# A change to a kernel

A Trainium2 kernel in raw Bass. Each change is traced through the code before it is run; then its result is given, and at the end why.

## The inputs

From the reference program:

~~~python
kernel_name = 'mk_conv_preact_d1_conv_nchw128_r4_7ad01b'
~~~

The reference program's inputs, by name, type and shape:

~~~text
x: float32 [32, 32, 110, 110]
L0_conv_conv_w: float32 [1, 32, 7, 7]
L0_conv_conv_b: float32 [1]
L0_conv_bn_g: float32 [1]
L0_conv_bn_b: float32 [1]
L0_conv_bn_m: float32 [1]
L0_conv_bn_v: float32 [1]
L0_conv_w_qkv: float32 [96, 32]
L0_conv_b_qkv: float32 [96]
L0_conv_w_o: float32 [32, 32]
L0_conv_b_o: float32 [32]
L0_conv_ln1_g: float32 [32]
L0_conv_ln1_b: float32 [32]
L0_conv_w1: float32 [64, 32]
L0_conv_b1: float32 [64]
L0_conv_w2: float32 [32, 64]
L0_conv_b2: float32 [32]
L0_conv_ln2_g: float32 [32]
L0_conv_ln2_b: float32 [32]
~~~

## The kernel

This version passes the check below. Parts that the changes do not touch are left out, as marked.

~~~python
import concourse.bass as bass
from concourse import mybir
from contextlib import ExitStack
def preact_conv_token_attention(
    nc, x, conv_w, conv_b, bn_g, bn_b, bn_m, bn_v, w_qkvT, b_qkv, w_oT, b_o, ln1_g, ln1_b,
    w1T, b1, w2T, b2, ln2_g, ln2_b, pos, const, out,
):
    f32, bf16, fp16, u32 = mybir.dt.float32, mybir.dt.bfloat16, mybir.dt.float16, mybir.dt.uint32
    ALU, ACT, AX = mybir.AluOpType, mybir.ActivationFunctionType, mybir.AxisListType.X
    B, C, H, _ = x.shape
    HW = H * H
    NB = 128 // C
    G = B // NB
    NH, HD = 8, C // 8
    K, HALF = 192, 96
    KS, DIL = 7, 5
    U = 30
    RQ, BLKS, BW = 30, 6, 5 * H
    XI, RT, RING = 4, 7, 40
    IW = RQ * H
    OUT_T, CUT = 11, (3 * H, 2 * H)
    FCH, FL = 32, 379
    PADDED = FCH * FL
# ... lines 24 to 30 stand in the diff
    imp_flat = [nc.dram_tensor(f"imp_flat{n}", [NB * PADDED, 1], f32).ap() for n in range(2)]
    parts_dram = nc.dram_tensor("parts_dram", [G, 3, NB, 120, H], bf16).ap()
    ctx = ExitStack()
    with ctx:
        def sb(name, shape, dt=f32):
            return ctx.enter_context(nc.sbuf_tensor(name, shape, dt))
        def pb(name, shape, dt=f32):
            return ctx.enter_context(nc.psum_tensor(name, shape, dt))
        counted = {}
        def raised(name, per=1, step=1):
            s = ctx.enter_context(nc.semaphore(name))
            counted[s.name] = per, step
            return s
        def upto(s, g, k=None):
            per, step = counted[s.name]
            return step * (per * g + (per if k is None else k + 1))
        NCONST = const.shape[1]
        cst = sb("cst", [128, NCONST])
        at = [0]
        def take(p, n):
            v = cst[0:p, at[0]:at[0] + n]
            at[0] += n
            return v
# ... lines 54 to 60 stand in the diff
        row_cols = take(H, 2)
        first_chunk = take(128, NB)
# ... lines 63 to 72 stand in the diff
        wv = sb("wv", [128, 128])
        wo = sb("wo", [128, 128])
        w1 = sb("w1", [128, 2, 128])
        w2 = sb("w2", [128, 64])
        qk_bias = sb("qk_bias", [128, 2])
        b1_col = sb("b1_col", [128, 1])
        rep = sb("rep", [HALF, 7, NB, C])
        bn = sb("bn", [H, 8])
        eps_col = sb("eps_col", [128, 2])
        X = sb("X", [128, XI, IW])
        xt = sb("xt", [112, 4, 512])
        rt = sb("rt", [112, RT, 512])
        imp_b = sb("imp_b", [128, 2 * IW], bf16)
        wgt = sb("wgt", [128, 2, 4 * H])
        res = sb("res", [128, RING * H])
        stats = sb("stats", [128, 28, 6])
        mom = sb("mom", [128, G * NB, 6])
        cvr = sb("cvr", [KS * OUT_T, 2, CW])
        y7 = sb("y7", [H, NB, KS, H])
        yy = sb("yy", [H, NB, H])
        ge = sb("ge", [H, NB, H])
# ... lines 94 to 101 stand in the diff
        eq = sb("eq", [H, NB, H], bf16)
        cg = sb("cg", [H, NB, H], bf16)
        ce = sb("ce", [H, NB, H])
        tot = sb("tot", [H, 8])
        off = sb("off", [H, 16])
        startend = sb("startend", [H, 2 * NB])
        cs = sb("cs", [H, NB, 112], bf16)
        hot_a = sb("hot_a", [H, NB, K], bf16)
        hot = sb("hot", [H, NB, K], bf16)
        im = ce
        parts = sb("parts", [H, 3, NB, H], bf16)
        col = sb("col", [HALF, 8])
        pixf = sb("pixf", [HALF, 3, 8])
        idx = sb("idx", [HALF, 2, 3, 8], u32)
        tok_x = sb("tok_x", [HALF, 2, 8, C])
        tok_pos = sb("tok_pos", [HALF, 8, C])
        tok_imp = sb("tok_imp", [HALF, 8])
        diag = sb("diag", [C, 256])
        tok2 = [sb(f"tok{n}", [HALF, 8, C]) for n in range(2)]
        tok_t = sb("tok_t", [128, K])
        q_t = sb("q_t", [128, K])
        k_t = sb("k_t", [128, K])
        vpad = sb("vpad", [HALF, 2, NB * NH + 3, 8])
        qm = sb("qm", [128, NH, K])
        pr = sb("pr", [HALF, 2, NH, K])
# ... lines 127 to 131 left out
        act_t = sb("act_t", [128, K])
        hid = sb("hid", [128, 2, K])
# ... lines 134 to 137 left out
        cv = pb("cv", [128, 512])
        xb = pb("xb", [128, 512])
        tr = pb("tr", [128, 512])
        ib = pb("ib", [128, 512])
        sc = pb("sc", [128, 2, 512])
        pp = pb("pp", [128, 512])
        ms = pb("ms", [128, 512])
        COUNT, OFFS, TOTS, THR = 440, 468, 476, 484
        cst_in = raised("cst_in", 1, 16)
        ready = raised("ready", 1, 16)
        w_in = raised("w_in", 1, 64)
        dve_set = raised("dve_set", 3)
        bn_rstd = raised("bn_rstd")
        x_in = [raised(f"x_in{i}", 1, 64) for i in range(XI)]
        x_pad = raised("x_pad", 1)
        xt_tr = raised("xt_tr", U)
        xt_cp = raised("xt_cp", U)
        tab_w = [raised(f"tab_w{i}", 1, 16) for i in range(4)]
        var_ok = raised("var_ok", NB)
        rstd_ok = raised("rstd_ok", NB)
        xn_ok = raised("xn_ok", 3 * NB)
        conv_ok = raised("conv_ok", 16)
        cv_cp = raised("cv_cp", 16)
        cv_w = [raised(f"cv_w{i}", NB, 16) for i in range(2)]
        y7_in = [raised(f"y7_in{b}", 1, 32) for b in range(NB)]
        y_ok = raised("y_ok", NB)
        gelu_ok = raised("gelu_ok")
        imp_ok = raised("imp_ok", 2)
# ... lines 166 to 171 stand in the diff
        tsel_ok = raised("tsel_ok")
        tb_ok = raised("tb_ok")
        tot_ok = raised("tot_ok")
        off_ok = raised("off_ok")
        hot_ok = raised("hot_ok")
        pick_ok = raised("pick_ok")
        im_ok = raised("im_ok")
        part_ok = raised("part_ok")
        parts_w = raised("parts_w", 1, 16)
        idx_ok = raised("idx_ok")
        tok_in = raised("tok_in", 1, 24 * 16)
        diag_ok = raised("diag_ok")
        rep_ok = raised("rep_ok")
        tok_ok = raised("tok_ok")
        tokt_ok = raised("tokt_ok")
        tokt_cp = raised("tokt_cp")
        qkv_ok = raised("qkv_ok")
        qk_cp = raised("qk_cp", 2)
        v_cp = raised("v_cp")
        qm_ok = raised("qm_ok", 4 * NB)
        s_ok = raised("s_ok", 32)
        least_ok = raised("least_ok", 32)
        e_ok = raised("e_ok", 32)
# ... lines 195 to 202 left out
        wo_ok = raised("wo_ok")
        v1_ok = raised("v1_ok")
        r1_ok = raised("r1_ok")
        t1_ok = raised("t1_ok")
        t1_tr = raised("t1_tr")
        t1_cp = raised("t1_cp")
        h_ok = raised("h_ok")
        h_cp = raised("h_cp")
        ff_ok = raised("ff_ok")
        v2_ok = raised("v2_ok")
        r2_ok = raised("r2_ok")
        t2_ok = raised("t2_ok")
        scat = raised("scat", 1, 8 * 16)
        rt_in = [raised(f"rt_in{i}", 1, 16) for i in range(RT)]
        ib_in = [raised(f"ib_in{i}", 2, 48) for i in range(2)]
        pad_w = raised("pad_w", 1, 64)
        rt_tr = raised("rt_tr", U)
        ib_ok = raised("ib_ok", U)
        wgt_ok = raised("wgt_ok", U)
        res_ok = raised("res_ok", U)
        fin_ok = raised("fin_ok", U)
        out_w = [raised(f"out_w{i}", 1, 64) for i in range(4)]
        own = {e: ctx.enter_context(nc.semaphore(f"own_{e}")) for e in ("dve", "act", "pool")}
# ... lines 226 to 233 stand in the diff
        SLOTS = range(INTO, U * G + BACK + 1)
        TWO_BANKS = next(g for g in range(G + 1) if U * g + BACK > U * (G - 1) + INTO + U - 1)
        def back_bank(g, u):
            return xb if g >= TWO_BANKS and u % 2 else tr
        def at(slot, first, n=1):
            g, k = (slot - first) // U, (slot - first) % U
            return [(g, k)] if k < n and 0 <= g < G else []
        def images(slot, first, n=1):
            return [(g, b, slot - first - U * g - BASE[b]) for g in range(G) for b in range(NB)
                    if 0 <= slot - first - U * g - BASE[b] < n]
        score_at, turn_at, value_at, mask_at = {}, {}, {}, {}
        for v, at0 in enumerate((0, 5, 12, 17)):
            for d, ks in enumerate(((0, 1), (2,), (3, 4), (5,), (6, 7))):
                score_at[at0 + d] = [8 * v + k for k in ks]
            for d, ks in enumerate(((0, 1), (2,), (3,), (4, 5), (6, 7))):
                turn_at[at0 + 3 + d] = [8 * v + k for k in ks]
            for d in range(4):
                value_at[at0 + 6 + d] = (2 * v + d // 2, d % 2)
                if v:
                    mask_at[at0 - 2 + d] = 4 * v + d
        rounds = [[] for _ in range(U)]
        round_end = {}
        for b in range(NB):
# ... lines 257 to 286 left out
        def _(sp):
# ... lines 288 to 314 left out
            sp.dma_start(conv_rows[:, KS * OUT_T * CW:CBLK], zrow[0:2 * NB, 0:CBLK - KS * OUT_T * CW]).then_inc(pad_w, 16)
# ... lines 316 to 329 left out
            def imp_parts_in(g, b):
# ... lines 331 to 335 left out
                elif g:
# ... lines 337 to 347 left out
            def round_out(g, r):
# ... lines 349 to 352 left out
                sp.dma_start(conv_rows[2 * b + q, 0:KS * OUT_T * CW].rearrange("(p x) -> p x", x=CW), cvr[:, q, :]
                             ).then_inc(cv_w[q], 16)
            def taps_in(g, b):
# ... lines 356 to 361 left out
                for q in range(2):
                    taps = conv_rows[2 * b + q].rearrange("(k x) -> k x", k=KS)[:, 0:55 * (H + 15)]
                    sp.dma_start(y7[55 * q:55 * q + 55, b], taps.rearrange("k (p r) -> p k r", r=H + 15)[:, :, 0:H]
# ... lines 365 to 371 left out
            def flat_load(g):
                sp.wait_ge(imp_w, upto(imp_w, g))
                sp.wait_ge(pad_w, upto(pad_w, 0))
                if g:
                    sp.wait_ge(cnt_ok, upto(cnt_ok, g - 1))
                sp.dma_start(flat[:], imp_flat[g % 2].rearrange("(p f) o -> p (f o)", f=FL)).then_inc(flat_in, 16)
# ... lines 378 to 385 left out
            for s in SLOTS:
# ... lines 387 to 413 left out
                for g, n in at(s, IMP_IN):
                    imp_load(g)
                for g, n in at(s, PARTS_OUT):
# ... lines 417 to 421 left out
        def _(pe):
            mm = nc.tensor.matmul
            def unit_in(g, u):
                n = U * g + u
                for b in range(NB):
                    if (RQ * b) // 4 == u:
                        m = NB * g + b
                        pe.wait_ge(x_in[m % XI], upto(x_in[m % XI], m // XI))
                if g == 0 and u >= 2:
                    pe.wait_ge(xt_cp, upto(xt_cp, 0, n - 2))
                elif g:
                    pe.wait_ge(xt_cp, upto(xt_cp, 0, n - 1))
                if u == 0:
                    pe.wait_ge(x_pad, upto(x_pad, 0))
                bank = tr if g == 0 and u % 2 else xb
                for r in range(4):
                    b, k = divmod(4 * u + r, RQ)
                    last = nc.tensor.transpose(bank[0:H, 128 * r:128 * r + 128], X[:, (NB * g + b) % XI, H * k:H * k + H], ident)
                last.then_inc(xt_tr, 1)
            def conv_part(g, r, first, last_z):
                b, q, half = r // 4, r // 2 % 2, r % 2
                m = NB * g + b
                if first == 0:
                    if r:
                        pe.wait_ge(cv_cp, upto(cv_cp, g, r - 1))
                    elif g:
                        pe.wait_ge(cv_cp, upto(cv_cp, g - 1))
                for z in range(first, last_z):
# ... lines 450 to 456 stand in the diff
            searched, backed, backed_xb = [], [], []
            sc_read, pp_read, ms_read = ([], []), [], []
            def count(g, k):
# ... lines 460 to 466 stand in the diff
                bank = back_bank(g, u)
                if bank is tr:
                    for value in backed[-1:]:
                        pe.wait_ge(res_ok, value)
                    for value in searched[-1:]:
                        pe.wait_ge(small_rd, value)
                    backed.append(upto(res_ok, g, u))
                else:
                    pe.wait_ge(xt_cp, upto(xt_cp, G - 1))
                    for value in backed_xb[-1:]:
                        pe.wait_ge(res_ok, value)
                    backed_xb.append(upto(res_ok, g, u))
                pe.wait_ge(rt_in[n % RT], upto(rt_in[n % RT], n // RT))
                for r in range(4):
                    last = nc.tensor.transpose(bank[:, H * r:H * r + H], rt[0:H, n % RT, 128 * r:128 * r + 128], ident[0:H, 0:H])
                last.then_inc(rt_tr, 1)
            def spread(g, u):
                for b in range(NB):
                    if (RQ * b) // 4 == u:
                        pe.wait_ge(ib_in[b % 2], upto(ib_in[b % 2], g, b // 2))
                if u:
                    pe.wait_ge(wgt_ok, upto(wgt_ok, g, u - 1))
                elif g:
                    pe.wait_ge(wgt_ok, upto(wgt_ok, g - 1))
                at0 = 4 * H * u % (2 * IW)
                mm(ib[:, 0:4 * H], bones[:], imp_b[:, at0:at0 + 4 * H], start=True, stop=True).then_inc(ib_ok, 1)
            def thresholds(g):
                for value in backed[-1:]:
                    pe.wait_ge(res_ok, value)
                searched.append(upto(small_rd, g, TOPK_STEPS))
                pe.wait_ge(tsel_ok, upto(tsel_ok, g))
                mm(tr[0:H, THR:THR + NB], ones[:, 0:H], tsel[:], start=True, stop=True).then_inc(tb_ok, 1)
            def offsets(g):
                for value in backed[-1:]:
                    pe.wait_ge(res_ok, value)
                searched.append(upto(small_rd, g))
                pe.wait_ge(tot_ok, upto(tot_ok, g))
                mm(tr[0:H, OFFS:OFFS + 8], tri, tot[:], start=True, stop=True)
                mm(tr[0:H, TOTS:TOTS + 8], ones[0:H, 0:H], tot[:], start=True, stop=True).then_inc(off_ok, 1)
            def pick(g):
# ... lines 507 to 511 left out
                for half in range(2):
                    for b in range(NB):
                        last = mm(sc[0:HALF, half, 112 * b:112 * b + 112], hot[:, b, HALF * half:HALF * half + HALF],
                                  cs[:, b, :], start=True, stop=True)
                last.then_inc(pick_ok, 1)
            def moments_spread(g):
# ... lines 518 to 521 left out
                mm(pp[0:HALF, 0:256], ones[0:C, 0:HALF], diag[:], start=True, stop=True).then_inc(rep_ok, 1)
# ... lines 523 to 529 left out
            def project(g):
# ... lines 531 to 538 left out
                mm(sc[:, 0, 0:K], wq[:], tok_t[:], start=True, stop=True)
                mm(sc[:, 1, 0:K], wk[:], tok_t[:], start=True, stop=True)
                for half in range(2):
                    last = mm(ms[0:HALF, 128 * half:128 * half + 128], tok_t[:, HALF * half:HALF * half + HALF], wv[:],
                              start=True, stop=True)
                last.then_inc(qkv_ok, 1)
            def scores(g, k):
# ... lines 546 to 553 left out
                for h in range(2):
                    last = mm(sc[0:HALF, k % 2, K * h:K * h + K], qm[:, 2 * pair + h, HALF * half:HALF * half + HALF],
# ... lines 556 to 568 left out
            def values(g, unit):
# ... lines 570 to 576 left out
                for hh in range(2):
                    for kh in range(2):
                        for q in range(4):
                            h = 4 * hh + q
                            last = mm(ms[32 * q:32 * q + 32, HALF * hh:HALF * hh + HALF], vpad[:, kh, NH * b + h:NH * b + h + 4, :].rearrange("p h d -> p (h d)"),
# ... lines 582 to 596 left out
            def mix_out(g):
                pe.wait_ge(oa_cp, upto(oa_cp, g))
                ms_read.append((v1_ok, upto(v1_ok, g)))
                for half in range(2):
                    last = mm(ms[0:HALF, 128 * half:128 * half + 128], act_t[:, HALF * half:HALF * half + HALF], wo[:],
# ... lines 602 to 611 left out
            def feed_in(g):
# ... lines 613 to 616 left out
                for pair in range(2):
                    last = mm(sc[:, 1, K * pair:K * pair + K], w1[:, pair, :], act_t[:], start=True, stop=True)
                last.then_inc(h_ok, 1)
            def feed_last(g):
                pe.wait_ge(h_cp, upto(h_cp, g))
                ms_read.append((v2_ok, upto(v2_ok, g)))
                for half in range(2):
                    for pair in range(2):
                        last = mm(ms[0:HALF, 128 * half + 64 * pair:128 * half + 64 * pair + 64],
# ... lines 626 to 628 left out
            for s in SLOTS:
# ... lines 630 to 651 left out
                for g, n in at(s, MASKS):
                    thresholds(g)
                for g, n in at(s, RANKS):
# ... lines 655 to 672 left out
                for g, n in at(s, SEARCH, TOPK_STEPS):
                    count(g, n)
                for g, n in at(s, 0, U):
                    for part in rounds[n][1:2]:
                        conv_part(g, part[0], part[1], part[2])
                for g, n in at(s, SCORES, U):
                    if n in value_at:
                        (values_turn if value_at[n][1] else values)(g, value_at[n][0])
                for g, n in at(s, PICK):
                    pick(g)
                for g, n in at(s, MIX):
                    mix(g)
        @block.scalar
        def _(act):
            mine = [0]
            A = nc.scalar.activation
            def link(ins):
                mine[0] += 1
                ins.then_inc(own["act"], 1)
                act.wait_ge(own["act"], mine[0])
            def unit_in(g, u):
                n = U * g + u
                act.wait_ge(xt_tr, upto(xt_tr, g, u))
                if n >= 4:
                    act.wait_ge(tab_w[n % 4], upto(tab_w[n % 4], n // 4 - 1))
                else:
# ... lines 699 to 704 stand in the diff
                if half == 0 and (g or b):
                    act.wait_ge(cv_w[q], upto(cv_w[q], 0, NB * g + b - 1))
                rows = cvr[:, q, :].rearrange("p (r j) -> p r j", j=H + 15)[:, 3 * half:5 if half else 3, 15:H + 15]
                nc.scalar.copy(rows, cv[0:KS * OUT_T, 0:CUT[half]].rearrange("p (r j) -> p r j", j=H)).then_inc(cv_cp, 1)
            def importance(g):
                act.wait_ge(y_ok, upto(y_ok, g))
                link(A(ge[:].rearrange("p b j -> p (b j)"), yy[:].rearrange("p b j -> p (b j)"), ACT.Gelu,
                       scale=bn[:, 5:6], bias=bn[:, 6:7]))
                A(ge[:], ge[:], ACT.Exp, scale=-1.0).then_inc(gelu_ok, 1)
            def unit_back(g, u):
                n = U * g + u
                act.wait_ge(ib_ok, upto(ib_ok, g, u))
                if n >= 2:
                    act.wait_ge(res_ok, upto(res_ok, 0, n - 2))
                for b, at0, w in spans(u):
                    last = A(wgt[:, n % 2, at0:at0 + w], ib[:, at0:at0 + w], ACT.Identity, scale=mom[:, NB * g + b, 2:3],
                             bias=eps_col[:, 1:2])
                last.then_inc(wgt_ok, 1)
            def embed(g):
                act.wait_ge(tokt_ok, upto(tokt_ok, g))
                nc.scalar.copy(tok_t[:], pp[:, 0:K]).then_inc(tokt_cp, 1)
            def project(g):
                act.wait_ge(qkv_ok, upto(qkv_ok, g))
# ... lines 728 to 730 left out
                A(q_t[:], sc[:, 0, 0:K], ACT.Identity, scale=-HD ** -0.5, bias=qk_bias[:, 0:1]).then_inc(qk_cp, 1)
                A(k_t[:], sc[:, 1, 0:K], ACT.Identity, bias=qk_bias[:, 1:2]).then_inc(qk_cp, 1)
            def exps(g, k):
# ... lines 734 to 737 left out
                elif pair == 0 and g:
                    act.wait_ge(pt_tr, upto(pt_tr, g - 1))
                for h in range(2):
                    last = A(pr[:, unit % 2, 2 * pair + h, :], sc[0:HALF, k % 2, K * h:K * h + K], ACT.Exp,
                             scale=-1.0, bias=least[:, k % 2, h:h + 1])
                last.then_inc(e_ok, 1)
            def turn(g, k):
# ... lines 745 to 748 left out
                elif k % 4 == 0 and g:
# ... lines 750 to 752 left out
            def values(g, unit):
# ... lines 754 to 756 left out
                elif g:
                    act.wait_ge(ot_tr, upto(ot_tr, g - 1))
                nc.scalar.copy(o_t[:], ms[:, 0:2 * HALF].rearrange("p (a q) -> p a q", a=2)).then_inc(ot_cp, 1)
            def mix(g):
                act.wait_ge(oa_tr, upto(oa_tr, g))
                nc.scalar.copy(act_t[:], ms[:, 256:256 + K]).then_inc(oa_cp, 1)
            def feed(g):
                act.wait_ge(t1_tr, upto(t1_tr, g))
                nc.scalar.copy(act_t[:], ms[:, 256:256 + K]).then_inc(t1_cp, 1)
            def feed_in(g):
                act.wait_ge(h_ok, upto(h_ok, g))
                A(hid[:].rearrange("p a q -> p (a q)"), sc[:, 1, 0:2 * K], ACT.Relu, bias=b1_col[:]).then_inc(h_cp, 1)
            for m in range(1, XI):
                for s in range(4):
                    load_x(act, m, s)
            for s in SLOTS:
                if s == 24:
                    act.wait_ge(ready, 16 * NL)
                    link(nc.scalar.mul(qk_bias[:, 0:1], qk_bias[:, 0:1], -HD ** -0.5))
                for g, n in at(s, INTO, U):
                    unit_in(g, n)
                for g, n in at(s, SCORES, U):
                    for k in turn_at.get(n, [])[0:1]:
                        turn(g, k)
                for g, n in at(s, SCORES, U):
                    for k in score_at.get(n, [])[0:1]:
                        exps(g, k)
                for g, n in at(s, BACK - 1, U):
                    unit_back(g, n)
                for g, n in at(s, SCORES, U):
                    for k in turn_at.get(n, [])[1:2]:
                        turn(g, k)
# ... lines 789 to 794 stand in the diff
                for g, n in at(s, 0, U):
                    if n in round_end:
                        round_copy(g, round_end[n])
                for g, n in at(s, MIX):
                    mix(g)
                for g, n in at(s, MIX + 3):
                    feed(g)
                for g, n in at(s, MIX + 4):
                    feed_in(g)
                for g, n in at(s, EMBED + 2):
                    embed(g)
                for g, n in at(s, EMBED + 3):
                    project(g)
                for g, n in at(s, GELU):
                    importance(g)
        @block.gpsimd
        def _(pool):
            gp = nc.gpsimd
            mine = [0]
            def link(ins):
                mine[0] += 1
                ins.then_inc(own["pool"], 1)
                pool.wait_ge(own["pool"], mine[0])
            def normalise(g, b, part):
                m = NB * g + b
                if part == 0:
                    pool.wait_ge(var_ok, upto(var_ok, g, b))
# ... lines 822 to 826 left out
                gp.tensor_scalar(v, v, mom[:, m, 3:4], mom[:, m, 2:3], ALU.add, ALU.mult).then_inc(xn_ok, 1)
            def split(g, n):
# ... lines 829 to 832 left out
                if n < 2:
                    link(gp.tensor_copy(parts[:, n], im[:]))
                    link(gp.tensor_tensor(im[:], im[:], parts[:, n], ALU.subtract))
# ... lines 836 to 851 left out
            def masked(g, j):
# ... lines 853 to 857 left out
                for h in range(2 * pair, 2 * pair + 2):
                    last = gp.tensor_scalar(qm[:, h, :], q_t[:], head_mask[:, NH * b + h:NH * b + h + 1], 1.0, ALU.mult, ALU.mult)
                last.then_inc(qm_ok, 1)
            def finish(g, u):
                pool.wait_ge(res_ok, upto(res_ok, g, u))
                first = 4 * H * ((U * g + u) % (RING // 4))
                for b, at0, w in spans(u):
                    v = res[:, first + at0:first + at0 + w]
                    last = gp.tensor_scalar(v, v, 1.0, mom[:, NB * g + b, 0:1], ALU.mult, ALU.add)
# ... lines 867 to 873 left out
            for s in SLOTS:
# ... lines 875 to 891 left out
                for g, n in at(s, GATHER, 12):
# ... lines 893 to 896 left out
                for k in range(3):
                    for g, n in at(s, SPLIT[k]):
# ... lines 899 to 903 left out
        def _(dve):
            v = nc.vector
            mine = [0]
            def post(ins):
                mine[0] += 1
                ins.then_inc(own["dve"], 1)
            def sync():
                dve.wait_ge(own["dve"], mine[0])
            def link(ins):
                post(ins)
                sync()
            CHUNKS = (0, 460, 918, 1376, 1834, 2292, 2750, 3026, 3300)
            def piece(m, n):
                if n == 0:
                    dve.wait_ge(x_in[m % XI], upto(x_in[m % XI], m // XI))
                p = 128 if n < 6 else 64
                lo, hi = CHUNKS[n], CHUNKS[n + 1]
                post(v.bn_stats(stats[0:p, n, :], X[0:p, m % XI, lo:hi]))
            def moments(m):
                sync()
                post(v.tensor_copy(stats[0:C, 8:16, :], stats[C:2 * C, 0:8, :]))
                post(v.tensor_copy(stats[0:C, 16:22, :], stats[2 * C:3 * C, 0:6, :]))
                post(v.tensor_copy(stats[0:C, 22:28, :], stats[3 * C:4 * C, 0:6, :]))
                sync()
                link(v.bn_aggr(mom[0:C, m, 0:2], stats[0:C].rearrange("p a b -> p (a b)")))
                post(v.tensor_scalar(mom[0:C, m, 3:4], mom[0:C, m, 0:1], -1.0, None, ALU.mult))
                post(v.tensor_scalar(mom[0:C, m, 4:5], mom[0:C, m, 1:2], EPS, None, ALU.add))
                sync()
                post(v.tensor_copy(mom[C:2 * C, m, :], mom[0:C, m, :]))
# ... lines 933 to 957 stand in the diff
                dve.wait_ge(small_rd, upto(small_rd, g, TOPK_STEPS))
                dve.wait_ge(imp_in, upto(imp_in, g))
                if g:
                    dve.wait_ge(part_ok, upto(part_ok, g - 1))
                for b in range(NB):
                    post(v.tensor_scalar(gt[:, b], imp[:, b], tb[:, b:b + 1], None, ALU.is_gt))
                    post(v.tensor_scalar(eq[:, b], imp[:, b], tb[:, b:b + 1], None, ALU.is_equal))
                sync()
                for b in range(NB):
                    post(v.tensor_tensor_scan(cg[:, b], gt[:, b], zrow[:], 0.0, ALU.add, ALU.add))
                    post(v.tensor_tensor_scan(ce[:, b], eq[:, b], zrow[:], 0.0, ALU.add, ALU.add))
                sync()
                link(v.tensor_copy(tot[:, 0:NB], cg[:, :, H - 1]))
                v.tensor_copy(tot[:, NB:2 * NB], ce[:, :, H - 1]).then_inc(tot_ok, 1)
            def find_ranks(g):
                dve.wait_ge(off_ok, upto(off_ok, g))
                post(v.tensor_copy(off[:, 0:8], tr[0:H, OFFS:OFFS + 8]))
                v.tensor_scalar(off[:, 8:12], tr[0:H, TOTS:TOTS + 4], -1.0, float(K), ALU.mult, ALU.add).then_inc(small_rd, 1)
                dve.wait_ge(small_rd, upto(small_rd, g))
                for b in range(NB):
                    post(v.tensor_scalar(ce[:, b], ce[:, b], off[:, 4 + b:5 + b], off[:, 8 + b:9 + b], ALU.add, ALU.min))
                post(v.tensor_tensor(off[:, 12:16], off[:, 4:8], off[:, 8:12], ALU.min))
                sync()
                for b in range(NB):
                    post(v.scalar_tensor_tensor(cs[:, b, 0:H], cg[:, b], off[:, b:b + 1], ce[:, b], op0=ALU.add, op1=ALU.add))
                post(v.tensor_tensor(startend[:, 0:NB], off[:, 0:4], off[:, 12:16], ALU.add))
                sync()
                post(v.tensor_copy(startend[:, NB:2 * NB], cs[:, :, H - 1]))
            def find_hot(g):
                sync()
                for b in range(NB):
                    post(v.tensor_scalar(hot_a[:, b], iota_k, startend[:, b:b + 1], None, ALU.is_ge))
                sync()
                for b in range(NB - 1):
                    post(v.scalar_tensor_tensor(hot[:, b], iota_k, startend[:, NB + b:NB + b + 1], hot_a[:, b],
                                                op0=ALU.is_lt, op1=ALU.mult))
                v.scalar_tensor_tensor(hot[:, NB - 1], iota_k, startend[:, 2 * NB - 1:2 * NB], hot_a[:, NB - 1],
                                       op0=ALU.is_lt, op1=ALU.mult).then_inc(hot_ok, 1)
            def find_rest(g):
# ... lines 997 to 999 left out
                v.scalar_tensor_tensor(im[:].rearrange("p b j -> p (b j)"), gt[:].rearrange("p b j -> p (b j)"), 0.5,
                                       imp[:].rearrange("p b j -> p (b j)"), op0=ALU.is_lt, op1=ALU.mult).then_inc(im_ok, 1)
            def find_index(g, half):
                dve.wait_ge(pick_ok, upto(pick_ok, g))
                sync()
                for b in range(NB):
                    k = NB * half + b
                    post(v.tensor_scalar(junk[0:HALF, H * b:H * b + H], sc[0:HALF, half, 112 * b:112 * b + H], slot_col[:, half:half + 1], None,
                                         ALU.is_le, ALU.add, accum_out=col[:, k:k + 1]))
# ... lines 1009 to 1011 left out
                for half in range(2):
# ... lines 1013 to 1015 left out
                    post(v.scalar_tensor_tensor(pixf[:, 2, ks], rows, float(H), col[:, ks], op0=ALU.mult, op1=ALU.add))
                    post(v.scalar_tensor_tensor(pixf[:, 0, ks], col[:, ks], 480.0, offs, op0=ALU.mult, op1=ALU.add))
                sync()
                post(v.tensor_tensor(pixf[:, 0], pixf[:, 0], tab_base, ALU.add))
                post(v.tensor_tensor(pixf[:, 1], pixf[:, 2], imp_base, ALU.add))
# ... lines 1021 to 1027 left out
            def importance(g, n):
# ... lines 1029 to 1031 left out
                link(v.tensor_scalar(yy[:, b], ge[:, b], 1.0, None, ALU.add))
                v.reciprocal(ge[:, b], yy[:, b]).then_inc(imp_ok, 1)
            def diagonals(g):
                eye = ident[0:C, 0:C].unsqueeze(1).to_broadcast([C, NB, C])
                for half, kind in enumerate((0, 2)):
                    last = v.tensor_tensor(diag[:, 128 * half:128 * half + 128].rearrange("p (b c) -> p b c", c=C), eye,
                                           mom[0:C, NB * g:NB * g + NB, kind].unsqueeze(2).to_broadcast([C, NB, C]), ALU.mult)
# ... lines 1039 to 1041 left out
            def embed(g):
# ... lines 1043 to 1051 left out
                for half in range(2):
                    ks = slice(NB * half, NB * half + NB)
                    post(v.tensor_tensor(tok[:, ks], tok[:, ks], r, ALU.mult))
                sync()
                link(v.tensor_tensor(tok[:], tok[:], tok_imp[:].unsqueeze(2).to_broadcast([HALF, 8, C]), ALU.mult))
                v.tensor_tensor(tok[:], tok[:], tok_pos[:], ALU.add).then_inc(tok_ok, 1)
            def value_rows(g):
                dve.wait_ge(qkv_ok, upto(qkv_ok, g))
                for half in range(2):
                    last = v.tensor_tensor(vpad[:, half, 0:NB * NH, 0:HD],
                                           ms[0:HALF, 128 * half:128 * half + 128].rearrange("p (h d) -> p h d", d=HD),
                                           rep[:, 0].rearrange("p b (h d) -> p (b h) d", d=HD), ALU.add)
# ... lines 1064 to 1066 left out
            def least_of(g, k):
# ... lines 1068 to 1070 left out
                elif g:
                    dve.wait_ge(e_ok, upto(e_ok, g - 1))
                v.tensor_reduce(least[:, k % 2], sc[0:HALF, k % 2, 0:2 * K].rearrange("p (h q) -> p h q", q=K),
                                AX, ALU.min).then_inc(least_ok, 1)
            def values(g, unit):
# ... lines 1076 to 1078 left out
                link(v.reciprocal(rden[:].rearrange("p a h -> p (a h)"), o[:, :, HD]))
                v.tensor_tensor(o_tok[:, half, b].rearrange("p (h d) -> p h d", d=HD), o[:, :, 0:HD],
                                rden[:].rearrange("p a h -> p (a h)").unsqueeze(2).to_broadcast([HALF, NH, HD]),
                                ALU.mult).then_inc(o_ok, 1)
            halves = slice(0, NB), slice(NB, 2 * NB)
            def norm_first(y, bias, res_in, out_v):
                for half in range(2):
                    post(v.tensor_tensor(out_v[:, halves[half]], y[:, halves[half]], rep[:, bias], ALU.add))
                sync()
                link(v.tensor_tensor(out_v[:], out_v[:], res_in[:], ALU.add))
                link(v.reduce_sum(rs[:, 0, :], out_v[:], AX))
                link(v.tensor_scalar(rs[:, 0, :], rs[:, 0, :], 1.0 / C, None, ALU.mult))
                link(v.tensor_tensor(out_v[:], out_v[:], rs[:, 0, :].unsqueeze(2).to_broadcast([HALF, 8, C]), ALU.subtract))
                link(v.tensor_tensor(sq[:], out_v[:], out_v[:], ALU.mult))
                link(v.reduce_sum(rs[:, 3, :], sq[:], AX))
                return v.tensor_scalar(rs[:, 1, :], rs[:, 3, :], 1.0 / C, EPS, ALU.mult, ALU.add)
            def norm_last(gain, shift, out_v):
                link(v.tensor_tensor(out_v[:], out_v[:], rs[:, 2, :].unsqueeze(2).to_broadcast([HALF, 8, C]), ALU.mult))
                for half in range(2):
                    post(v.tensor_tensor(out_v[:, halves[half]], out_v[:, halves[half]], rep[:, gain], ALU.mult))
                sync()
                post(v.tensor_tensor(out_v[:, halves[0]], out_v[:, halves[0]], rep[:, shift], ALU.add))
                return v.tensor_tensor(out_v[:, halves[1]], out_v[:, halves[1]], rep[:, shift], ALU.add)
            def unit_back(g, u):
# ... lines 1103 to 1108 left out
                first = 4 * H * (n % (RING // 4))
                for b, at0, w in spans(u):
                    last = v.scalar_tensor_tensor(res[:, first + at0:first + at0 + w], back_bank(g, u)[:, at0:at0 + w],
                                                  mom[:, NB * g + b, 0:1], wgt[:, n % 2, at0:at0 + w],
                                                  op0=ALU.subtract, op1=ALU.mult)
                    if at0 + w < 4 * H:
                        post(last)
                last.then_inc(res_ok, 1)
            for w in (ms, imp_b, w_conv, wq, wk, wv, wo, w1, w2, y7, vpad, zrow, xt, mom, cvr, rs):
                post(v.memset(w[:], 0.0))
            post(v.memset(eps_col[:, 0:1], -0.5))
            post(v.memset(eps_col[:, 1:2], 1.0))
            sync()
            v.memset(X[64:128, :, 5 * BW:IW], 0.0).then_inc(x_pad, 1)
            v.memset(vpad[:, :, 0:NB * NH, HD:HD + 1], 1.0).then_inc(dve_set, 1)
            for n in range(8):
                piece(0, n)
            moments(0)
            dve.wait_ge(cst_in, upto(cst_in, 0))
            dve.wait_ge(w_in, upto(w_in, 0))
            for z in range(8):
                for s in range(4):
                    low = 4 * (z // 4 * 2 + z % 4) + s - OUT_T * (z // 4) - 3
# ... lines 1132 to 1140 stand in the diff
            v.tensor_copy(bones[:], bones_f).then_inc(dve_set, 1)
            for s in SLOTS:
                if s == 26:
                    dve.wait_ge(ready, 16 * NL)
                    link(v.tensor_scalar(bn[:, 7:8], bn[:, 4:5], EPS, None, ALU.add))
                    v.tensor_tensor(bn[:, 6:7], bn[:, 0:1], bn[:, 3:4], ALU.subtract).then_inc(dve_set, 1)
                if s == 29:
                    dve.wait_ge(bn_rstd, upto(bn_rstd, 0))
# ... lines 1149 to 1163 stand in the diff
                            piece(NB * g + b, k)
                for g, n in at(s, SCORES, U):
                    if n in value_at and value_at[n][1]:
                        values(g, value_at[n][0])
                for b in range(NB):
                    for g, n in at(s, SUM[b]):
                        importance_sum(g, b)
                for g, n in at(s, GELU + 1):
                    importance(g, 0)
                    importance(g, 1)
                for g, n in at(s, MASKS - 1):
                    find_first(g)
                for g, n in at(s, MASKS):
                    find_masks(g)
                for g, n in at(s, RANKS):
                    find_ranks(g)
                for g, n in at(s, RANKS + 1):
                    find_hot(g)
                for g, n in at(s, INDEX):
                    find_index(g, 0)
                    find_index(g, 1)
                for g, n in at(s, REST):
                    find_rest(g)
# ... lines 1187 to 1202 left out
                for g, n in at(s, MIX + 6):
                    dve.wait_ge(r2_ok, upto(r2_ok, g))
                    link(norm_last(5, 6, rb))
                    v.tensor_tensor(rb[:], rb[:], tok_x[:, g % 2], ALU.add).then_inc(t2_ok, 1)
# ... lines 1207 to 1209 left out
def constants(H, C, NB, NH, K):
# ... lines 1211 to 1217 left out
    return np.concatenate([wide(a) for a in (
        np.eye(128), np.ones((128, 128)), rows[:, None] < rows[None, :], p[:, None] // 32 == p[None, :] // 32,
        (p[:, None] // (C // NH)) == np.arange(NB * NH)[None, :], np.tile(np.arange(K), (H, 1)),
# ... lines 1221 to 1256 left out
~~~

## The check

Each version is built for the chip and then run in the instruction-level simulator with its race detector on. The run must end, and the outputs must be finite and agree with the reference within bounds. A version can fail by a data race, a semaphore race, a deadlock, NaN or inf, wrong values, a read of memory that it has not written, or a refusal by the build. The simulator fills memory that was never written with NaN and refuses most reads of bytes that still belong to an earlier tile. The race detector takes semaphore waits and drains, with what follows from them, as order. Queue order serves between TensorE's matmuls and transposes, except in the row-tile case below; on another engine it does not order a compute instruction's write after an earlier compute instruction's read, whatever the distance. It also counts as data races, when nothing orders them, two engines on one PSUM bank and 32-partition quadrant, reads included; two matmuls from different row tiles of one tiling mode into one bank and quadrant; and two Pool instructions in which different Q7 cores both read or both write the same 16 partitions, the cores being counted from each operand's start partition. A wait on an engine's compute instruction covers its earlier compute instructions. Most reads of SBUF or PSUM bytes last written under another tensor's name are refused, padding included.

## Change 1, to the kernel above

~~~diff
--- before.py
+++ after.py
@@ -24,7 +24,8 @@
     CW, CBLK = 5 * (H + 15), 7 * (55 * (H + 15) + 5)
     BASE, TALL = (0, 8, 15, 23), (8, 7, 8, 7)
     EPS = 1e-5
-    TOPK_STEPS = 25
+    SIGN_STEPS, EXACT_STEPS = 24, 2
+    TOPK_STEPS = SIGN_STEPS + EXACT_STEPS
     table = [nc.dram_tensor(f"table{n}", [112 * NB * RQ * 4, C], f32).ap() for n in range(G)]
     table_jn = [t.rearrange("(j x) c -> j (x c)", j=112) for t in table]
     conv_rows = nc.dram_tensor("conv_rows", [NB * 2, CBLK], f32).ap()
@@ -54,7 +55,7 @@
         ident = take(128, 128)
         ones = take(128, 128)
         tri = take(H, H)
-        blk_f = take(128, 128)
+        blk = take(128, 128)
         head_mask = take(128, NB * NH)
         iota_k = take(H, K)
         slot_col = take(HALF, 2)
@@ -63,10 +64,9 @@
         tab_base = take(HALF, 8)
         imp_base = take(HALF, 8)
         bones_f = take(128, 128)
-        blk = sb("blk", [128, 128], fp16)
         bones = sb("bones", [128, 128], bf16)
         zrow = sb("zrow", [H, H])
-        w_conv = sb("w_conv", [128, 8, 128])
+        w_conv = sb("w_conv", [128, 8, KS * OUT_T])
         w_small = sb("w_small", [128, KS, KS])
         wq = sb("wq", [128, 128])
         wk = sb("wk", [128, 128])
@@ -94,8 +94,9 @@
         imp = sb("imp", [H, NB, H])
         flat = sb("flat", [128, FL])
         th = sb("th", [128, 4])
-        cnt = sb("cnt", [128, 1], fp16)
+        cnt = sb("cnt", [128, 1])
         tsel = sb("tsel", [128, NB])
+        act_junk = sb("act_junk", [128, FL], bf16)
         junk = sb("junk", [128, 4 * H], bf16)
         tb = sb("tb", [H, NB])
         gt = sb("gt", [H, NB, H], bf16)
@@ -166,6 +167,7 @@
         imp_w = raised("imp_w", 1, 16)
         flat_in = raised("flat_in", 1, 16)
         imp_in = raised("imp_in", 1, 16)
+        th_ok = raised("th_ok", TOPK_STEPS)
         cnt_ok = raised("cnt_ok", TOPK_STEPS)
         cnt_sum = raised("cnt_sum", TOPK_STEPS)
         small_rd = raised("small_rd", TOPK_STEPS + 2)
@@ -226,8 +228,8 @@
         block = ctx.enter_context(nc.Block())
         LOAD, INTO, MOMENTS, NORMAL = -21, -11, -5, (-3, -2, -1)
         TAPS, SUM, GELU, IMP_OUT, FLAT = (10, 17, 25, 31), (13, 20, 28, 33), 34, 36, 38
-        SEARCH, IMP_IN, MASKS, RANKS, PICK, INDEX = 40, 58, 65, 66, 68, 69
-        GATHER, REST, SPLIT, PARTS_OUT = 70, 74, (80, 84, 86), 90
+        SEARCH, IMP_IN, MASKS, RANKS, PICK, INDEX = 40, 58, 66, 67, 68, 69
+        GATHER, REST, SPLIT, PARTS_OUT = 70, 75, (80, 84, 86), 90
         EMBED, SCORES = 84, 88
         MIX, SCATTER, BACK = SCORES + 27, SCORES + 34, SCORES + 40
         IMPB = (BACK - 3, BACK + 1, BACK + 9, BACK + 16)
@@ -450,7 +452,7 @@
                     blk_in = 2 * q + z
                     pe.wait_ge(xn_ok, upto(xn_ok, g, 3 * b + blk_in // 2))
                     at0 = BW * blk_in + CUT[0] * half
-                    last = mm(cv[:, 0:CUT[half]], w_conv[:, 4 * q + z],
+                    last = mm(cv[0:KS * OUT_T, 0:CUT[half]], w_conv[:, 4 * q + z],
                               X[:, m % XI, at0:at0 + CUT[half]], start=z == 0, stop=z == 3)
                 if last_z == 4:
                     last.then_inc(conv_ok, 1)
@@ -460,7 +462,7 @@
                 for value in backed[-1:]:
                     pe.wait_ge(res_ok, value)
                 pe.wait_ge(cnt_ok, upto(cnt_ok, g, k))
-                mm(tr[:, COUNT + k:COUNT + k + 1], blk[:], cnt[:], start=True, stop=True).then_inc(cnt_sum, 1)
+                mm(tr[:, COUNT + k:COUNT + k + 1], blk, cnt[:], start=True, stop=True).then_inc(cnt_sum, 1)
                 searched.append(upto(small_rd, g, k))
             def unit_back(g, u):
                 n = U * g + u
@@ -699,6 +701,11 @@
                     act.wait_ge(dve_set, upto(dve_set, 0, 0))
                 bank = tr if g == 0 and u % 2 else xb
                 nc.scalar.copy(xt[0:H, n % 4, :], bank[0:H, :]).then_inc(xt_cp, 1)
+            def count(g, k):
+                act.wait_ge(th_ok, upto(th_ok, g, k))
+                if k == 0:
+                    act.wait_ge(flat_in, upto(flat_in, g))
+                A(act_junk[:], flat[:], ACT.Sign, bias=th[:, 0:1], accum_out=cnt[:]).then_inc(cnt_ok, 1)
             def round_copy(g, r):
                 b, q, half = r // 4, r // 2 % 2, r % 2
                 act.wait_ge(conv_ok, upto(conv_ok, g, r))
@@ -789,6 +796,8 @@
                 for g, n in at(s, SCORES, U):
                     for k in score_at.get(n, [])[1:2]:
                         exps(g, k)
+                for g, n in at(s, SEARCH, SIGN_STEPS):
+                    count(g, n)
                 for g, n in at(s, SCORES, U):
                     if n in value_at and value_at[n][1] == 0:
                         values(g, value_at[n][0])
@@ -933,25 +942,36 @@
                 post(v.tensor_copy(mom[2 * C:3 * C, m, :], mom[0:C, m, :]))
                 sync()
                 v.tensor_copy(mom[3 * C:4 * C, m, :], mom[0:C, m, :]).then_inc(var_ok, 1)
-            def count(g, k):
-                if k == 0:
-                    dve.wait_ge(flat_in, upto(flat_in, g))
-                    link(v.memset(th[:, 0:1], 0.4375 + 0.5))
-                v.tensor_scalar(junk[:, 0:FL], flat[:], th[:, 0:1], None, ALU.is_ge, ALU.add, accum_out=cnt[:]).then_inc(cnt_ok, 1)
+            LOW, ALL = 0.4375, FCH * FL
+            def begin(g):
+                if g:
+                    dve.wait_ge(cnt_sum, upto(cnt_sum, g - 1))
+                v.memset(th[:, 0:1], -(LOW + 0.5)).then_inc(th_ok, 1)
             def refine(g, k):
                 dve.wait_ge(cnt_sum, upto(cnt_sum, g, k))
                 step = 2.0 ** -(k + 1)
+                v.tensor_scalar(th[:, 1:2], tr[:, COUNT + k:COUNT + k + 1], 2 * K - ALL - 0.5, -step, ALU.is_ge, ALU.mult
+                                ).then_inc(small_rd, 1)
+                dve.wait_ge(small_rd, upto(small_rd, g, k))
+                if k < SIGN_STEPS - 1:
+                    v.scalar_tensor_tensor(th[:, 0:1], th[:, 1:2], step / 2, th[:, 0:1], op0=ALU.add, op1=ALU.add).then_inc(th_ok, 1)
+                else:
+                    link(v.scalar_tensor_tensor(th[:, 2:3], th[:, 1:2], step, th[:, 0:1], op0=ALU.add, op1=ALU.add))
+                    link(v.tensor_scalar(th[:, 2:3], th[:, 2:3], -1.0, None, ALU.mult))
+                    v.tensor_scalar(th[:, 3:4], th[:, 2:3], step, None, ALU.add).then_inc(th_ok, 1)
+            def count(g, k):
+                dve.wait_ge(th_ok, upto(th_ok, g, k))
+                v.tensor_scalar(junk[:, 0:FL], flat[:], th[:, 3:4], None, ALU.is_ge, ALU.add, accum_out=cnt[:]).then_inc(cnt_ok, 1)
+            def settle(g, k):
+                dve.wait_ge(cnt_sum, upto(cnt_sum, g, k))
+                step = 2.0 ** -k
                 v.tensor_scalar(th[:, 1:2], tr[:, COUNT + k:COUNT + k + 1], K - 0.5, step, ALU.is_ge, ALU.mult).then_inc(small_rd, 1)
                 dve.wait_ge(small_rd, upto(small_rd, g, k))
-                if k < TOPK_STEPS - 2:
-                    link(v.scalar_tensor_tensor(th[:, 0:1], th[:, 1:2], -step / 2, th[:, 0:1], op0=ALU.add, op1=ALU.add))
-                elif k == TOPK_STEPS - 2:
-                    link(v.scalar_tensor_tensor(th[:, 2:3], th[:, 1:2], -step, th[:, 0:1], op0=ALU.add, op1=ALU.add))
-                    link(v.tensor_scalar(th[:, 0:1], th[:, 2:3], step / 2, None, ALU.add))
-                else:
-                    link(v.tensor_tensor(th[:, 3:4], th[:, 1:2], th[:, 2:3], ALU.add))
+                link(v.tensor_tensor(th[:, 2:3], th[:, 1:2], th[:, 2:3], ALU.add))
+                if k < TOPK_STEPS - 1:
+                    v.tensor_scalar(th[:, 3:4], th[:, 2:3], step / 2, None, ALU.add).then_inc(th_ok, 1)
             def find_first(g):
-                v.tensor_scalar(tsel[:], first_chunk, th[:, 3:4], None, ALU.mult).then_inc(tsel_ok, 1)
+                v.tensor_scalar(tsel[:], first_chunk, th[:, 2:3], None, ALU.mult).then_inc(tsel_ok, 1)
             def find_masks(g):
                 dve.wait_ge(tb_ok, upto(tb_ok, g))
                 v.tensor_copy(tb[:], tr[0:H, THR:THR + NB]).then_inc(small_rd, 1)
@@ -1132,9 +1152,8 @@
                     t0, t1 = max(0, low), min(OUT_T - 1, low + KS - 1)
                     if t0 <= t1 and 4 * (z // 4 * 2 + z % 4) + s < 2 * OUT_T:
                         q = slice(C * s, C * s + C)
-                        taps = w_conv[q, z, 0:KS * OUT_T].rearrange("p (k t) -> p k t", t=OUT_T)
+                        taps = w_conv[q, z].rearrange("p (k t) -> p k t", t=OUT_T)
                         post(v.tensor_copy(taps[:, :, t0:t1 + 1], w_small[q, :, t0 - low:t1 - low + 1]))
-            post(v.tensor_copy(blk[:], blk_f))
             for b in range(NB):
                 post(v.tensor_copy(cs[:, b, 110:112], row_cols))
             sync()
@@ -1149,15 +1168,19 @@
                     dve.wait_ge(dve_set, upto(dve_set, 0, 2))
                     link(v.tensor_tensor(bn[:, 5:6], bn[:, 1:2], bn[:, 7:8], ALU.mult))
                     link(v.tensor_scalar(bn[:, 6:7], bn[:, 6:7], bn[:, 5:6], bn[:, 2:3], ALU.mult, ALU.add))
-                for g, n in at(s, SEARCH, TOPK_STEPS):
-                    count(g, n)
+                for g, n in at(s, SEARCH):
+                    begin(g)
+                for g, n in at(s, SEARCH + SIGN_STEPS, EXACT_STEPS):
+                    count(g, SIGN_STEPS + n)
                 for g, n in at(s, BACK, U):
                     unit_back(g, n)
                 for g, n in at(s, SCORES, U):
                     for k in score_at.get(n, [])[0:2]:
                         least_of(g, k)
-                for g, n in at(s, SEARCH, TOPK_STEPS):
+                for g, n in at(s, SEARCH, SIGN_STEPS):
                     refine(g, n)
+                for g, n in at(s, SEARCH + SIGN_STEPS, EXACT_STEPS):
+                    settle(g, SIGN_STEPS + n)
                 for g, b, n in images(s, INTO, 6):
                     if g or b:
                         for k in ((0, 1), (2,), (3,), (4,), (5,), (6, 7))[n]:
~~~

### Trace

**1. The hunks.**
- Constants: `SIGN_STEPS, EXACT_STEPS = 24, 2`, so `TOPK_STEPS` goes from 25 to 26.
- `blk` becomes an fp32 view of `cst`; the fp16 `blk` tile goes. `w_conv` shrinks to `[128, 8, 77]`.
- `cnt` becomes fp32; `act_junk` (bf16, 758 bytes) is new.
- New semaphore `th_ok`, per 26.
- MASKS 65→66, RANKS 66→67, REST 74→75; PICK 68 and INDEX 69 stay.
- The conv matmul writes `cv[0:77]`; the PE `count` reads `blk` from `cst`.
- ScalarE gains `count` with Sign, `accum_out=cnt[:]`, in its slot loop.
- VectorE: `begin`, `refine`, `count`, `settle`; `find_first` reads `th[:, 2:3]`.
- Setup: the taps view is adapted, the `blk` copy removed. The VectorE slot loop gets the new calls.

**2. Semaphore totals.** `th_ok`: `begin` gives 1, `refine` k=0..22 gives 23, `refine` k=23 gives 1 (on `th[:, 3:4]`), `settle` k=24 gives 1, k=25 none: 26, as declared. ScalarE `count` k waits for k+1: k=0 needs `begin`; k=12 needs 13, `begin` plus refines 0..11; k=23 needs 24. VectorE counts 24 and 25 need 25 and 26. `cnt_ok`: 24 from ScalarE, 2 from VectorE, 26. `small_rd`: 26 reads, then `find_masks` and `find_ranks`, 28 = TOPK_STEPS + 2. `thresholds` appends index 26, value 27, which is `find_masks`. All agree.

**3. Can `cnt_ok` be met by the wrong engine's increment?** VectorE's `count` 24 comes after `dve.wait_ge(th_ok, ...)` at 25, whose increment follows the wait on `cnt_sum` 24, which follows PE's wait on `cnt_ok` 24. In the next group, ScalarE's first increment waits on `begin(g)`, which waits for `cnt_sum` of the whole previous group. The increments form one chain, so no semaphore race.

**4. Hazards on `cnt`, `th`, `flat` and the junk tiles.** ScalarE rewrites `cnt` at k+1 only after `th_ok` k+2, issued by `refine` k after `cnt_sum` k, so PE's read is done. `th[:, 0:1]` is rewritten by `refine` k after that same `cnt_sum`, hence after ScalarE's bias read. `th[:, 1:2]` is rewritten by `refine` k+1; its earlier reader is the instruction that incremented `th_ok`, which the chain through ScalarE, PE and `cnt_sum` covers. At k=23 the two `link` calls protect `th[:, 2:3]`. `settle` 24 links its add; the read of `th[:, 2:3]` for `th[:, 3:4]` is closed by `count` 25's wait on `th_ok` 26. `act_junk` is write after write on one engine, separated by the same chain.
VectorE reads `flat` without its own `flat_in` wait, but ScalarE's k=0 wait precedes everything in its chain. The next `flat_load` waits for all 26 `cnt_ok`, the last from VectorE, which follows every ScalarE count.

**5. PSUM bank `tr`.** Count columns run 440..465, below OFFS 468; back transposes use 0..439 (H = 110, from CHUNKS ending at 3300 = 30·110). PE's `count` k+1 after VectorE's read of column k: `th_ok` follows `dve.wait_ge(small_rd, ...)`. `count` waits for `backed[-1]`, and `unit_back` waits for `searched[-1]`. The first count of the next group against `find_ranks`' read: `find_ranks` waits `small_rd` before `begin` issues, and PE is behind `begin` through ScalarE. No unordered pair. ScalarE's own count touches only SBUF.

**6. Deadlock from the new ScalarE wait?** In slot s, ScalarE's `count` k waits on `refine` k-1 of slot s-1 (or `begin` early in slot s). `refine` of s-1 needs PE's `count` of s-1, which needs ScalarE's `count` of s-1. ScalarE never waits on PE's count of its own slot, so later ScalarE work in slot s cannot be held by PE's slot-s count. In VectorE, `least_of` precedes `refine`, so `exps` ahead of ScalarE's count is fed. No cycle.

**7. Moved slots.** Last settle is slot 40+25 = 65; `find_first` at MASKS-1 = 65 comes later in the same loop body. PE `thresholds` at 66, `find_masks` at 66, `offsets` and `find_ranks` at 67. `find_hot` is now at 68, the same slot as PICK. Does PE `pick` block VectorE? It stands near the end of PE's slot; only `mix` follows it, at phase 25, not phase 8. VectorE work before `find_hot` needs only earlier PE work, so `pick` waits and proceeds. `find_index` at 69 then has its matmul; `score_at` is empty at n=10 and 11, so `sc` stays free there.
MASKS and RANKS swap parity against the back transposes: slot 66+90 = 156 is u=28 (`tr`), slot 157 is u=29. If PE's `unit_back` stood after `offsets` in the loop body, the passing code's RANKS at 66 would already have held it behind `find_ranks` with a `tr` unit once G ≥ 4; with smaller G they do not overlap. The loop lines are left out, but the printed ones show no new cycle. REST at 75 is still before SPLIT at 80, and pool works behind `im_ok`.

**8. Does the search find the same threshold?** One image has 32·379 = 12128 entries, 28 of padding, for which the sign is -1 if zero, as a threshold test needs (the fill lines are partly left out). The sum is 2·gt + eq - ALL, so the test means 2·gt + eq ≥ 2K. True implies at least K entries ≥ c; false implies the K-th value ≤ c, the upper end now inclusive.
Bias: k=0 gives -0.9375; true adds -0.5+0.25, so c rises by 0.25, else falls by 0.25. At k=23, step 2^-24: true gives `th2` = -c, false -c+step; negation gives the low end. `th3` = low + 2^-24.
`settle` 24 uses 2^-24 with count ≥ 192, resolving the inclusive end; `settle` 25 uses 2^-25 for values below 0.5. For values above 0.5 the extra half step rounds to a neighbour: to the same low (add rounds back), or one ulp up, where the count falls short. The threshold is the K-th value exactly. The affine is one fused rounding, so the sign is exact.

**9. Operand legality.** The Trainium skill's ScalarE page lists sign among the table functions, allows a `[128,1]` pointer bias and an accumulator output; all operands are SBUF and `cnt` is fp32, so nothing is accumulated in low precision. `blk` and `cnt` are both fp32. `blk` lies in `cst`, loaded before VectorE passes `cst_in`, which precedes `begin`. The removed copy was only a `post`, numbered dynamically; `dve_set` keeps its 3.

**10. Conv.** `w_conv` has 77 columns, all zeroed by memset then filled through `(k t)`; `cv[0:77]` is all that `round_copy` reads. The Trainium skill's PSUM page has the first matmul clear the quadrants it writes, so accumulation holds. SBUF shrinks: 1632 + 256 bytes saved against 758 plus a few.

**11. Weighing.** No fault was met. The riskiest new access is ScalarE's rewrite of `cnt` and read of `th`, closed by `act.wait_ge(th_ok, upto(th_ok, g, k))`. The remaining doubt is in left-out PE loop lines. The forecast is that the version passes.

Verdict before the run: it passes the check (chance of passing: 86 in 100).

### Result

The version passed the check. It also gave the right result on a Trainium2 chip.

## Why change 1 passed

A near version deadlocked:

~~~text
DeadlockException: Deadlock detected!
simulate(): machine quiescent with 13 timeline(s) still parked — deadlock:
  Core 0: DVE waits for PE, PE waits for DVE.
  Core 0: DVE is stuck at I-18412 (EventSemaphore, just before kernel.py:1093): s_ok (Sem157) is 16 and must be >= 17. PE I-3759 (Matmult, kernel.py:557) would add 1, but comes 1 instruction after I-3758, where PE is stuck; 239 more instructions would add to it.
  Core 0: PE is stuck at I-3758 (Matmult, kernel.py:557): idx_ok (Sem146) is 1 and must be >= 2. DVE I-18446 (TensorCopy, kernel.py:1044) would add 1, but comes 24 instructions after I-18412, where DVE is stuck; 6 more instructions would add to it.
[cut]
~~~

From that version to this one:

~~~diff
--- before.py
+++ after.py
@@ -229,6 +229,6 @@
         LOAD, INTO, MOMENTS, NORMAL = -21, -11, -5, (-3, -2, -1)
         TAPS, SUM, GELU, IMP_OUT, FLAT = (10, 17, 25, 31), (13, 20, 28, 33), 34, 36, 38
-        SEARCH, IMP_IN, MASKS, RANKS, PICK, INDEX = 40, 58, 66, 67, 69, 70
-        GATHER, REST, SPLIT, PARTS_OUT = 71, 75, (80, 84, 86), 90
+        SEARCH, IMP_IN, MASKS, RANKS, PICK, INDEX = 40, 58, 66, 67, 68, 69
+        GATHER, REST, SPLIT, PARTS_OUT = 70, 75, (80, 84, 86), 90
         EMBED, SCORES = 84, 88
         MIX, SCATTER, BACK = SCORES + 27, SCORES + 34, SCORES + 40
@@ -797,9 +797,9 @@
                     for k in score_at.get(n, [])[1:2]:
                         exps(g, k)
+                for g, n in at(s, SEARCH, SIGN_STEPS):
+                    count(g, n)
                 for g, n in at(s, SCORES, U):
                     if n in value_at and value_at[n][1] == 0:
                         values(g, value_at[n][0])
-                for g, n in at(s, SEARCH, SIGN_STEPS):
-                    count(g, n)
                 for g, n in at(s, 0, U):
                     if n in round_end:
~~~

It could break most easily where `pick`, `find_index` and `scores` share the `sc` banks. Slots repeat every 30. Group 0's `score_at` has k=14, 15 at n=9 (slot 97), nothing at n=10 and 11, then k=16, 17 at n=12 (slot 100). Group 1's PICK must write `sc`, and INDEX must read it, in that gap. `SEARCH, IMP_IN, MASKS, RANKS, PICK, INDEX = 40, 58, 66, 67, 68, 69` places them at slots 98 and 99.

The near version had 69 and 70, so group 1's `find_index` fell in slot 100. There VectorE issues `least_of` before `find_index`. The message fits: VectorE waits for `s_ok` 17 (group 0, k=16). The PE matmul that would supply it comes after a wait for `idx_ok` 2 (group 1), which later VectorE work would supply. The rule comes from the code and message: an engine's queue stops at an unmet wait, so its later increments cannot arrive.

A second order probably matters too, but it was not run alone: ScalarE's `count` stands before `values`, while PE's `count` stands before `values`. The reverse on ScalarE would likely close another cycle at slot 101, though the wait in ScalarE's `values` is left out.

The trace in hindsight. The forecast was right. One clause, in step 6, is false; its conclusion of no cycle holds. Step 7 decided it: "`score_at` is empty at n=10 and 11, so `sc` stays free there", which recounts correctly and is exactly the margin the near version lost. It closed this in one clause, without saying that slot 100 would be fatal. Step 6 says that later ScalarE work in a slot "cannot be held by PE's slot-s count". That is false: ScalarE's `round_copy` waits on `conv_ok`, which PE's `conv_part` raises, and one `conv_part` loop stands after PE's `count`. Such a wait closes no cycle through PE's `count` because ScalarE's own `count` stands ahead of it. Step 6 covers `exps` but omits ScalarE's `values`, whose place after `count` likely matters for the same reason. Step 7's parity argument rested on left-out PE loop lines and on the earlier code; the pass settles that no cycle arises there in this run. Step 8's padding doubt rested on partly left-out lines; the correct values, on the chip too, settle it.

To carry over. When moving a slot constant in a schedule that repeats every U slots, add U once for each earlier group still in flight and compare with that group's use of the same PSUM banks, then check on which side of the same-slot waits the releasing instruction stands in its engine's queue.
